# A change to a kernel

A Trainium2 kernel in raw Bass for eight cores. Each change is traced through the code before it is run; then its result is given, and at the end why.

## The inputs

From the reference program:

~~~python
kernel_name = 'mk_dlrm_tower_d1_rec_r8_9e8cac'
~~~

The reference program's inputs, by name, type and shape, before any split over the cores:

~~~text
dense_ctx: float32 [2048, 16]
ids: int32 [2048, 40]
tbl_0: float32 [12500, 32]
tbl_1: float32 [125000, 32]
tbl_2: float32 [12500, 32]
tbl_3: float32 [1250, 32]
tbl_4: float32 [125000, 32]
tbl_5: float32 [1250, 32]
tbl_6: float32 [1000, 32]
tbl_7: float32 [1250, 32]
tbl_8: float32 [1000, 32]
tbl_9: float32 [1250, 32]
tbl_10: float32 [1000, 32]
tbl_11: float32 [1000, 32]
tbl_12: float32 [1000, 32]
tbl_13: float32 [125000, 32]
tbl_14: float32 [125000, 32]
tbl_15: float32 [1000, 32]
tbl_16: float32 [12500, 32]
tbl_17: float32 [12500, 32]
tbl_18: float32 [1250, 32]
tbl_19: float32 [1000, 32]
tbl_20: float32 [12500, 32]
tbl_21: float32 [1000, 32]
tbl_22: float32 [1000, 32]
tbl_23: float32 [1000, 32]
tbl_24: float32 [125000, 32]
tbl_25: float32 [1000, 32]
tbl_26: float32 [12500, 32]
tbl_27: float32 [12500, 32]
tbl_28: float32 [125000, 32]
tbl_29: float32 [12500, 32]
tbl_30: float32 [12500, 32]
tbl_31: float32 [1000, 32]
tbl_32: float32 [1250, 32]
tbl_33: float32 [1000, 32]
tbl_34: float32 [12500, 32]
tbl_35: float32 [12500, 32]
tbl_36: float32 [1000, 32]
tbl_37: float32 [1000, 32]
tbl_38: float32 [12500, 32]
tbl_39: float32 [1000, 32]
W_top1: float32 [32, 512]
b_top1: float32 [512]
W_top2: float32 [512, 256]
b_top2: float32 [256]
W_top3: float32 [256, 1]
L0_rec_W: float32 [780, 32, 32]
L0_rec_dense_w: float32 [780, 16]
L0_rec_dense_b: float32 [16]
L0_rec_gamma: float32 [16]
L0_rec_beta: float32 [16]
~~~

## The kernel

This version passes the check below.

~~~python
from contextlib import ExitStack
import concourse.bass as bass
from concourse import mybir
F32 = mybir.dt.float32
F32R = mybir.dt.float32r
I32 = mybir.dt.int32
U16 = mybir.dt.uint16
ALU = mybir.AluOpType
ACT = mybir.ActivationFunctionType
CORES = 8
P = 128
BATCH = 2048
NB = BATCH // CORES
BT = NB // P
FIELDS = 40
E = 32
D = 16
LN_EPS = 0.001
HID1, HID2 = 512, 256
M1, M2 = HID1 // P, HID2 // P
CF = P // E
CHUNKS = FIELDS // CF
ALONE_WITH = {0: None, 2: None, 4: 2, 6: None, 8: 6}
BATCHES = [((0, 0),)]
for _J in range(1, CHUNKS):
    _slots = [(I, _J) for I in range(_J + 1)]
    if _J % 2 == 0:
        _slots.pop()
        if ALONE_WITH[_J] is not None:
            _slots += [(ALONE_WITH[_J], ALONE_WITH[_J]), (_J, _J)]
    BATCHES += [tuple(_slots[n:n + 2]) for n in range(0, len(_slots), 2)]
OPS = [[(r, I, J) for r in rs for I, J in slots if CF * I + r < CF * J + CF - 1] for slots in BATCHES for rs in ((0, 1), (2, 3))]
NO, N_BATCH = len(OPS), len(BATCHES)
FIRST_BATCH = [min(b for b in range(N_BATCH) if BATCHES[b][-1][1] == J) for J in range(CHUNKS)]
UNIT0 = [sum(len(us) for us in OPS[:o]) for o in range(NO)]
NU = sum(len(us) for us in OPS)
W_BLOCK0 = [J * (J + 1) // 2 for J in range(CHUNKS + 1)]
T_RING, PROD_RING, RED_LAG = 3, 6, 2
def tile_of(o, n):
    return (n + len(OPS[o - 1]) * (o % 2)) % CF
TILE_UNITS = [[UNIT0[o] + n for o in range(NO) for n in range(len(OPS[o])) if tile_of(o, n) == tile]
              for tile in range(CF)]
HOT_FIELDS = [6, 8, 10, 11, 12, 15, 19, 21, 22, 23, 25, 31, 33, 36, 37, 39, 3, 5, 7, 9]
GATHER_FIELDS = [f for f in range(FIELDS) if f not in HOT_FIELDS]
HOT_CHUNKS = (0, 1, 2, 4, 6)
GATHER_CHUNKS = (3, 5, 7, 8, 9)
HOT_K = {0: 8, 1: 8, 2: 8, 4: 8, 6: 10}
ONES = [(J, k) for J in HOT_CHUNKS for k in range(HOT_K[J])]
ONES_RING = 14
DVE_BEFORE = {
    (0, 0): 0, (0, 1): 0, (0, 2): 0, (0, 3): 0, (0, 4): 0, (0, 5): 0,
    (1, 0): 0, (1, 1): 0, (1, 2): 0, (1, 3): 0, (1, 4): 0, (1, 5): 0, (1, 6): 0,
    (2, 0): 2, (2, 1): 2, (2, 2): 2, (2, 3): 2, (2, 4): 2, (2, 5): 2,
    (4, 0): 4, (4, 2): 6, (4, 4): 7,
    (6, 0): 15, (6, 4): 17, (6, 8): 19,
}
ACT_ONES = [q for q, block in enumerate(ONES) if block not in DVE_BEFORE]
ROW_BLOCKS = max(HOT_K.values())
_FIELDS_OF = {J: (HOT_FIELDS[CF * HOT_CHUNKS.index(J):] if J in HOT_CHUNKS else GATHER_FIELDS[CF * GATHER_CHUNKS.index(J):])[:CF]
              for J in range(CHUNKS)}
ORDER = [f for J in range(CHUNKS) for f in _FIELDS_OF[J]]
TBL0 = {J: sum(CF * HOT_K[i] for i in HOT_CHUNKS if i < J) for J in HOT_CHUNKS}
TBL_BLOCKS = sum(CF * HOT_K[i] for i in HOT_CHUNKS)
W_CHUNKS = [0, 3, 5, 7, 8, CHUNKS]
W_PARTS = [(W_BLOCK0[a], W_BLOCK0[b]) for a, b in zip(W_CHUNKS, W_CHUNKS[1:])]
DW_CHUNKS = [0, 4, 6, 8, CHUNKS]
DW_PARTS = [(UNIT0[2 * FIRST_BATCH[a]], UNIT0[2 * FIRST_BATCH[b]] if b < CHUNKS else NU)
            for a, b in zip(DW_CHUNKS, DW_CHUNKS[1:])]
LOADS = [
    ('ids', 0), ('table', 0), ('ids', 1), ('w', 0), ('table', 1), ('ids', 2), ('table', 2), ('dw', 0), ('ident', 0),
    ('ids', 4), ('w', 1), ('gathered', 3), ('table', 4), ('ids', 6), ('dw', 1), ('w', 2),
    ('gathered', 5), ('table', 6), ('dw', 2), ('w', 3), ('gathered', 7), ('w', 4), ('dw', 3), ('const', 0),
]
ACT_COPIES = {2: 0, 4: 1}
PIECES = {b: [] for b in range(-1, N_BATCH)}
PIECES[-1] = [('pick', ONES.index((0, k))) for k in range(HOT_K[0])]
for _J in range(1, CHUNKS):
    _first, _count = FIRST_BATCH[_J - 1], FIRST_BATCH[_J] - FIRST_BATCH[_J - 1]
    if _J in GATHER_CHUNKS:
        PIECES[FIRST_BATCH[_J] - 1].append(('rows', _J))
    else:
        for _k in range(HOT_K[_J]):
            PIECES[_first + _k * _count // HOT_K[_J]].append(('pick', ONES.index((_J, _k))))
WARM_START, WARM_STATS, WARM_NORM = 22, 4, 3
def dlrm_tower(nc, dram, y_out):
    with ExitStack() as stack:
        def sb(name, shape, dt=F32):
            return stack.enter_context(nc.sbuf_tensor(name, shape, dt))
        def psum(name, shape):
            return stack.enter_context(nc.psum_tensor(name, shape, F32))
        def sem(name):
            return stack.enter_context(nc.semaphore(name))
        t_ps = psum("t_ps", [P, T_RING, 2, 2, NB])
        h_ps = psum("h_ps", [P, 512])
        plain_ps = psum("plain_ps", [P, 2, NB])
        w = sb("w", [P, W_BLOCK0[CHUNKS], P])
        dw = sb("dw", [P, NU * D])
        n_idx = len(GATHER_FIELDS) * BT
        idx = sb("idx", [P, n_idx + 2 * ROW_BLOCKS], I32)
        row_no = idx[:, n_idx:].bitcast(F32).rearrange("p (s k) -> p s k", s=2)
        x_rows = sb("x_rows", [P, len(GATHER_CHUNKS), BT, P])
        hot_ids = sb("hot_ids", [P, len(HOT_CHUNKS), CF * NB], U16)
        hot_tbl = sb("hot_tbl", [P, TBL_BLOCKS, E])
        hot_ones = sb("hot_ones", [P, ONES_RING, CF, NB])
        one = sb("one", [P, 1])
        x_cols = sb("x_cols", [P, CHUNKS, NB])
        prod = sb("prod", [P, PROD_RING, CF, NB])
        ident = sb("ident", [P, P])
        warm = sb("warm", [P, NB], F32R)
        h_sb = sb("h_sb", [P, NB])
        sel_sb = sb("sel_sb", [P, D])
        sel_t = sb("sel_t", [D, P])
        centre = sb("centre", [D, P])
        sel_c = sb("sel_c", [P, P])
        stats = sb("stats", [P, BT, 6])
        mv = sb("mv", [P, BT, 2])
        eps = sb("eps", [P, 1])
        std = sb("std", [P, BT])
        inv = sb("inv", [P, BT])
        no_use, no_use2 = sb("no_use", [P, 1]), sb("no_use2", [P, 1])
        gamma_sb = sb("gamma_sb", [P, 1])
        cat_t = sb("cat_t", [P, NB])
        y_sb = sb("y_sb", [1, NB])
        b1_sb = sb("b1_sb", [P, M1])
        spare = hot_ones[:].rearrange("p q c b -> p (q c b)")
        a1 = spare[:, 0:M1 * NB].rearrange("p (m b) -> p m b", m=M1)
        a2 = spare[:, M1 * NB:(M1 + M2) * NB].rearrange("p (m b) -> p m b", m=M2)
        scaled, normed = [spare[:, (M1 + M2 + n) * NB:(M1 + M2 + n + 1) * NB] for n in (0, 1)]
        w2_sb = spare[:, 2048:2048 + M1 * HID2].rearrange("p (m h) -> p m h", m=M1)
        w1_sb = spare[:, 3072:3072 + P]
        b2_sb = sb("b2_sb", [P, M2])
        w3_sb = sb("w3_sb", [P, M2])
        s_ids = sem("s_ids")
        s_ident_in = sem("s_ident_in")
        s_dw = [sem(f"s_dw{n}") for n in range(len(DW_PARTS))]
        s_const = sem("s_const")
        s_hot_ids = {J: sem(f"s_hot_ids{J}") for J in HOT_CHUNKS}
        s_hot_tbl = {J: sem(f"s_hot_tbl{J}") for J in HOT_CHUNKS}
        s_ones_dve = sem("s_ones_dve")
        s_ones_act = sem("s_ones_act")
        s_far = sem("s_far")
        s_one = sem("s_one")
        s_sent = sem("s_sent")
        s_picked = sem("s_picked")
        s_w = [sem(f"s_w{n}") for n in range(len(W_PARTS))]
        s_x = {J: sem(f"s_x{J}") for J in GATHER_CHUNKS}
        s_warm = sem("s_warm")
        s_plain = sem("s_plain")
        s_cols_act = sem("s_cols_act")
        s_cols_dve = sem("s_cols_dve")
        s_t = sem("s_t")
        s_prod = sem("s_prod")
        s_red = sem("s_red")
        s_ones = sem("s_ones")
        s_h = sem("s_h")
        s_z = sem("s_z")
        s_eps = sem("s_eps")
        s_stats = sem("s_stats")
        s_var = sem("s_var")
        s_inv = sem("s_inv")
        s_centre = sem("s_centre")
        s_sel_c = sem("s_sel_c")
        s_centred = sem("s_centred")
        s_scaled = sem("s_scaled")
        s_inv_cols = sem("s_inv_cols")
        s_normed = sem("s_normed")
        s_std = sem("s_std")
        s_h1 = sem("s_h1")
        s_a1_act = sem("s_a1_act")
        s_a1_dve = sem("s_a1_dve")
        s_h2 = sem("s_h2")
        s_a2_act = sem("s_a2_act")
        s_a2_dve = sem("s_a2_dve")
        s_yps = sem("s_yps")
        s_y = sem("s_y")
        s_out = sem("s_out")
        CONSTS = [(sel_sb[:], "sel"), (sel_t[:], "sel_t"), (centre[:], "centre"), (gamma_sb[:], "gamma"),
                  (cat_t[:], "ctx_in"), (w1_sb, "w1"), (b1_sb[:], "b1"), (w2_sb, "w2"),
                  (b2_sb[:], "b2"), (w3_sb[:], "w3")]
        N_CONST = len(CONSTS)
        GATHERED = 16 * BT * CF
        def slots_of(o):
            n = len(OPS[o])
            if len(BATCHES[o // 2]) == 1:
                return t_ps[:, o % T_RING, 0:n, 0, :]
            return t_ps[:, o % T_RING].rearrange("p n s b -> p (n s) b")[:, 0:n, :]
        t_banks = t_ps[:].rearrange("p o n s b -> p (o n) (s b)")
        z_ps = plain_ps[:, 0, 0:BT * D].rearrange("p (t d) -> p t d", d=D)
        sel_c_ps = plain_ps[:, 1, 0:P]
        centred_ps = t_banks[:, 0, 0:NB]
        inv_ps = t_banks[:, 1, 0:NB]
        h1_ps = [t_banks[:, 2 + m, 0:NB] for m in range(M1)]
        h2_ps = [[t_banks[:, 0, 0:P], t_banks[:, 1, 0:P]], [h_ps[:, 0:P], plain_ps[:, 0, 0:P]]]
        y_ps = [t_banks[0:1, 2, 0:P], t_banks[0:1, 3, 0:P]]
        def wait_cols(engine, n):
            if n <= len(ACT_COPIES):
                engine.wait_ge(s_cols_act, n)
            else:
                engine.wait_ge(s_cols_dve, n - len(ACT_COPIES))
        block = stack.enter_context(nc.Block())
        def load(step, n):
            if step == 'ids':
                h = HOT_CHUNKS.index(n)
                nc.sync.dma_start(hot_ids[:, h, :], dram["hot_ids"][h]).then_inc(s_hot_ids[n], 16)
            elif step == 'gathered':
                nc.sync.wait_ge(s_x[n], GATHERED)
            elif step == 'ident':
                nc.sync.dma_start(ident[:, :], dram["ident"]).then_inc(s_ident_in, 16)
            elif step == 'table':
                b0, b1 = TBL0[n], TBL0[n] + CF * HOT_K[n]
                nc.sync.dma_start(hot_tbl[:, b0:b1, :].rearrange("p b e -> p (b e)"),
                                  dram["hot_tables"][:, b0 * E:b1 * E]).then_inc(s_hot_tbl[n], 16)
            elif step == 'w':
                g0, g1 = W_PARTS[n]
                nc.sync.dma_start(w[:, g0:g1, :].rearrange("p g c -> p (g c)"), dram["w"][:, g0 * P:g1 * P]).then_inc(s_w[n], 16)
            else:
                cols = slice(DW_PARTS[n][0] * D, DW_PARTS[n][1] * D)
                nc.sync.dma_start(dw[:, cols], dram["dw"][:, cols]).then_inc(s_dw[n], 16)
        @block.sync
        def _(sp):
            for step, n in LOADS:
                if step != 'const':
                    load(step, n)
                    continue
                sp.wait_ge(s_picked, len(ONES))
                for dst, src in CONSTS:
                    sp.dma_start(dst, dram[src]).then_inc(s_const, 16)
            sp.wait_ge(s_y, BT)
            sp.dma_start(y_out, y_sb[:, :]).then_inc(s_out, 16)
            sp.wait_ge(s_out, 16)
        @block.gpsimd
        def _(pool):
            pool.wait_ge(s_ids, 16)
            for n, J in enumerate(GATHER_CHUNKS):
                for t in range(BT):
                    for c in range(CF):
                        at = (n * BT + t) * CF + c
                        if at:
                            pool.wait_ge(s_sent, at)
                        pool.indirect_dma_start(
                            x_rows[:, n, t, E * c:E * c + E], None, dram[f"tbl_{ORDER[CF * J + c]}"],
                            bass.IndirectOffsetOnAxis(ap=idx[:, at:at + 1], axis=0), engine_sem=s_sent,
                        ).then_inc(s_x[J], 16)
        @block.scalar
        def _(act):
            def copy_y(t):
                act.wait_ge(s_yps, t + 1)
                nc.scalar.activation(y_sb[:, t * P:t * P + P], y_ps[t], ACT.Copy).then_inc(s_y, 1)
            nc.scalar.dma_start(idx[:, :], dram["ids_in"]).then_inc(s_ids, 16)
            act.wait_ge(s_one, 1)
            nc.scalar.activation(no_use[:, :], one[:, :], ACT.Abs)
            act.wait_ge(s_ids, 16)
            for made, q in enumerate(ACT_ONES):
                J, k = ONES[q]
                if made in ACT_COPIES:
                    chunk = ACT_COPIES[made]
                    act.wait_ge(s_picked, ONES.index((chunk, HOT_K[chunk] - 1)) + 1)
                    nc.scalar.activation(x_cols[:, chunk, :], plain_ps[:, 0, :], ACT.Copy).then_inc(s_cols_act, 1)
                if made == 0 or ONES[ACT_ONES[made - 1]][0] != J:
                    act.wait_ge(s_hot_ids[J], 16)
                if q >= ONES_RING:
                    act.wait_ge(s_picked, q + 1 - ONES_RING)
                block = hot_ones[:, q % ONES_RING].rearrange("p c b -> p (c b)")
                nc.scalar.activation(block, hot_ids[:, HOT_CHUNKS.index(J), :], ACT.Abs,
                                     bias=row_no[:, 1, k:k + 1]).then_inc(s_far, 1)
                act.wait_ge(s_far, made + 1)
                nc.scalar.activation(block, block, ACT.Relu, bias=one[:, 0:1], scale=-1.0).then_inc(s_ones_act, 1)
            act.wait_ge(s_const, 16 * N_CONST)
            act.wait_ge(s_eps, 1)
            nc.scalar.activation(no_use2[:, :], eps[:, :], ACT.Sqrt)
            act.wait_ge(s_centre, 1)
            nc.scalar.activation(sel_c[:, :], sel_c_ps, ACT.Copy).then_inc(s_sel_c, 1)
            act.wait_ge(s_red, NO)
            nc.scalar.activation(h_sb[:, :], h_ps[:, 0:NB], ACT.Copy).then_inc(s_h, 1)
            act.wait_ge(s_var, 1)
            nc.scalar.activation(std[:, :], mv[:, :, 1], ACT.Sqrt, bias=eps[:, :]).then_inc(s_std, 1)
            for m in range(0, M1, 2):
                act.wait_ge(s_h1, m + 1)
                nc.scalar.activation(a1[:, m, :], h1_ps[m], ACT.Relu, bias=b1_sb[:, m:m + 1]).then_inc(s_a1_act, 1)
            for t in range(BT):
                act.wait_ge(s_h2, M2 * t + 1)
                nc.scalar.activation(a2[:, 0, t * P:t * P + P], h2_ps[t][0], ACT.Relu,
                                     bias=b2_sb[:, 0:1]).then_inc(s_a2_act, 1)
                if t:
                    copy_y(t - 1)
            copy_y(BT - 1)
        @block.vector
        def _(dve):
            nc.vector.memset(one[:, :], 1.0).then_inc(s_one, 1)
            nc.vector.memset(warm[:, :].bitcast(F32), 1.0).then_inc(s_warm, 1)
            nc.vector.memset(h_ps[:, 0:NB], 1.0).then_inc(s_ones, 1)
            nc.vector.memset(eps[:, :], LN_EPS).then_inc(s_eps, 1)
            def ones(q):
                J, k = ONES[q]
                if k == 0:
                    dve.wait_ge(s_hot_ids[J], 16)
                if q >= ONES_RING:
                    dve.wait_ge(s_picked, q + 1 - ONES_RING)
                nc.vector.tensor_scalar(hot_ones[:, q % ONES_RING].rearrange("p c b -> p (c b)"),
                                        hot_ids[:, HOT_CHUNKS.index(J), :], row_no[:, 0, k:k + 1], None,
                                        ALU.is_equal).then_inc(s_ones_dve, 1)
            dve.wait_ge(s_ids, 16)
            for o, units in enumerate(OPS):
                n, J = len(units), units[-1][2]
                for block, before in DVE_BEFORE.items():
                    if before == o:
                        ones(ONES.index(block))
                if o == 2 * FIRST_BATCH[J]:
                    if J >= len(ACT_COPIES):
                        if J in GATHER_CHUNKS:
                            dve.wait_ge(s_plain, GATHER_CHUNKS.index(J) + 1)
                        else:
                            dve.wait_ge(s_picked, ONES.index((J, HOT_K[J] - 1)) + 1)
                        nc.vector.tensor_copy(x_cols[:, J, :], plain_ps[:, 0, :]).then_inc(s_cols_dve, 1)
                    wait_cols(dve, J + 1)
                dve.wait_ge(s_t, o + 1)
                if o >= PROD_RING:
                    dve.wait_ge(s_red, o + 1 - PROD_RING)
                if units[0][2] == J:
                    xj = x_cols[:, J, :].rearrange("p (u b) -> p u b", u=1).to_broadcast([P, n, NB])
                    nc.vector.tensor_tensor(prod[:, o % PROD_RING, 0:n, :], slots_of(o), xj, ALU.mult).then_inc(s_prod, 1)
                    continue
                other = units[0][2]
                for u in range(0, n, 2):
                    last = nc.vector.tensor_tensor(prod[:, o % PROD_RING, u:u + 2, :], slots_of(o)[:, u:u + 2, :],
                                                   x_cols[:, other:J + 1:J - other, :], ALU.mult)
                last.then_inc(s_prod, 1)
            dve.wait_ge(s_z, 1)
            for t in range(BT):
                last = nc.vector.bn_stats(stats[:, t, :], z_ps[:, t, :])
            last.then_inc(s_stats, 1)
            dve.wait_ge(s_stats, 1)
            for t in range(BT):
                last = nc.vector.bn_aggr(mv[:, t, :], stats[:, t, :])
            last.then_inc(s_var, 1)
            dve.wait_ge(s_const, 16 * N_CONST)
            dve.wait_ge(s_centred, 1)
            nc.vector.tensor_scalar(scaled, centred_ps, gamma_sb[:, 0:1], None, ALU.mult).then_inc(s_scaled, 1)
            dve.wait_ge(s_std, 1)
            nc.vector.reciprocal(inv[:, :], std[:, :]).then_inc(s_inv, 1)
            dve.wait_ge(s_scaled, 1)
            dve.wait_ge(s_inv_cols, 1)
            nc.vector.tensor_tensor(normed, inv_ps, scaled, ALU.mult).then_inc(s_normed, 1)
            for m in range(1, M1, 2):
                dve.wait_ge(s_h1, m + 1)
                nc.vector.tensor_scalar(a1[:, m, :], h1_ps[m], b1_sb[:, m:m + 1], 0.0, ALU.add, ALU.max).then_inc(s_a1_dve, 1)
            for t in range(BT):
                dve.wait_ge(s_h2, M2 * t + 2)
                nc.vector.tensor_scalar(a2[:, 1, t * P:t * P + P], h2_ps[t][1], b2_sb[:, 1:2], 0.0, ALU.add,
                                        ALU.max).then_inc(s_a2_dve, 1)
        @block.tensor
        def _(pe):
            def keep_up(n, spare):
                for _ in range(n):
                    nc.tensor.matmul(spare, warm[:, 0:P], warm[:, :], start=True, stop=True)
            def pick(q):
                J, k = ONES[q]
                if k == 0:
                    pe.wait_ge(s_hot_tbl[J], 16)
                    if J:
                        wait_cols(pe, J)
                if (J, k) in DVE_BEFORE:
                    pe.wait_ge(s_ones_dve, sum(block in DVE_BEFORE for block in ONES[:q + 1]))
                else:
                    pe.wait_ge(s_ones_act, ACT_ONES.index(q) + 1)
                for c in range(CF):
                    last = nc.tensor.matmul(plain_ps[E * c:E * c + E, 0, :], hot_tbl[:, TBL0[J] + c * HOT_K[J] + k, :],
                                            hot_ones[:, q % ONES_RING, c, :], start=(k == 0), stop=(k == HOT_K[J] - 1),
                                            tile_position=(0, E * c))
                last.then_inc(s_picked, 1)
            def rows(J):
                if J == GATHER_CHUNKS[0]:
                    pe.wait_ge(s_ident_in, 16)
                wait_cols(pe, J)
                pe.wait_ge(s_x[J], GATHERED)
                for t in range(BT):
                    last = nc.tensor.transpose(plain_ps[:, 0, t * P:t * P + P], x_rows[:, GATHER_CHUNKS.index(J), t, :],
                                               ident[:, :])
                last.then_inc(s_plain, 1)
            def interact(b):
                slots = BATCHES[b]
                J, newest = slots[-1][1], max(I for I, _ in slots)
                pair = (2 * b, 2 * b + 1)
                for n, (first, _) in enumerate(W_PARTS):
                    if b == FIRST_BATCH[J] and W_BLOCK0[J] == first:
                        pe.wait_ge(s_w[n], 16)
                wait_cols(pe, newest + 1)
                for slot, of in enumerate(slots):
                    for o in pair:
                        if slot == 0 and o >= T_RING:
                            pe.wait_ge(s_prod, o + 1 - T_RING)
                        for r in [r for r, I, J_of in OPS[o] if (I, J_of) == of]:
                            rows = slice(E * r, E * r + E)
                            last = nc.tensor.matmul(t_ps[:, o % T_RING, r % 2, slot, :], w[rows, W_BLOCK0[of[1]] + of[0], :],
                                                    x_cols[rows, of[0], :], start=True, stop=True, tile_position=(E * r, 0))
                        if slot == len(slots) - 1:
                            last.then_inc(s_t, 1)
            def reduce(o):
                pe.wait_ge(s_prod, o + 1)
                if o == 0:
                    pe.wait_ge(s_ones, 1)
                for part, (first, _) in enumerate(DW_PARTS):
                    if UNIT0[o] == first:
                        pe.wait_ge(s_dw[part], 16)
                for n in range(len(OPS[o])):
                    u, tile = UNIT0[o] + n, tile_of(o, n)
                    last = nc.tensor.matmul(h_ps[E * tile:E * tile + D, 0:NB], dw[:, u * D:u * D + D],
                                            prod[:, o % PROD_RING, n, :], start=(u == TILE_UNITS[tile][0]),
                                            stop=(u == TILE_UNITS[tile][-1]), tile_position=(0, E * tile))
                last.then_inc(s_red, 1)
            def pieces(b):
                for piece, n in PIECES[b]:
                    if piece == 'pick':
                        pick(n)
                    else:
                        rows(n)
            pe.wait_ge(s_warm, 1)
            keep_up(WARM_START, plain_ps[:, 1, :])
            for b in range(N_BATCH):
                if b == 0:
                    pieces(-1)
                interact(b)
                if b >= RED_LAG:
                    reduce(2 * (b - RED_LAG))
                    reduce(2 * (b - RED_LAG) + 1)
                pieces(b)
            pe.wait_ge(s_const, 16 * N_CONST)
            wait_cols(pe, CHUNKS)
            nc.tensor.matmul(sel_c_ps, sel_t[:, :], centre[:, :], start=True, stop=True).then_inc(s_centre, 1)
            for o in range(2 * (N_BATCH - RED_LAG), NO):
                reduce(o)
            def output(t):
                for m in range(M2):
                    pe.wait_ge(s_a2_dve if m else s_a2_act, t + 1)
                    last = nc.tensor.matmul(y_ps[t], w3_sb[:, m:m + 1], a2[:, m, t * P:t * P + P],
                                            start=(m == 0), stop=(m == M2 - 1))
                last.then_inc(s_yps, 1)
            def first_layer(m, values, start):
                rows = slice(2 * D * m, 2 * D * m + 2 * D)
                return nc.tensor.matmul(h1_ps[m], w1_sb[rows, :], values[rows, :], start=start, stop=not start,
                                        tile_position=(2 * D * m, 0))
            for m in range(M1):
                first_layer(m, cat_t, True)
            pe.wait_ge(s_sel_c, 1)
            pe.wait_ge(s_h, 1)
            for t in range(BT):
                last = nc.tensor.matmul(z_ps[:, t, :], h_sb[:, t * P:t * P + P], sel_sb[:, :], start=True, stop=True)
            last.then_inc(s_z, 1)
            nc.tensor.matmul(centred_ps, sel_c[:, :], h_sb[:, :], start=True, stop=True).then_inc(s_centred, 1)
            keep_up(WARM_STATS, h_ps[:, NB:2 * NB])
            pe.wait_ge(s_inv, 1)
            for t in range(BT):
                last = nc.tensor.matmul(inv_ps[:, t * P:t * P + P], inv[:, t:t + 1].to_broadcast([P, P]), ident[:, :],
                                        start=True, stop=True)
            last.then_inc(s_inv_cols, 1)
            keep_up(WARM_NORM, h_ps[:, NB:2 * NB])
            pe.wait_ge(s_normed, 1)
            for m in range(M1):
                first_layer(m, normed, False).then_inc(s_h1, 1)
            for t in range(BT):
                rows = slice(t * P, t * P + P)
                for q in range(M1):
                    if t == 0:
                        pe.wait_ge(s_a1_dve if q % 2 else s_a1_act, q // 2 + 1)
                    for m in range(M2):
                        last = nc.tensor.matmul(h2_ps[t][m], w2_sb[:, q, m * P:m * P + P], a1[:, q, rows],
                                                start=(q == 0), stop=(q == M1 - 1))
                        if q == M1 - 1:
                            last.then_inc(s_h2, 1)
                if t:
                    output(t - 1)
            output(BT - 1)
def kernel(**inputs):
    import numpy as np
    from concourse.bass_utils import run_bass_kernel_spmd
    nc = bass.Bass("TRN2", target_bir_lowering=False)
    x = {n: np.ascontiguousarray(a) for n, a in inputs.items()}
    assert all(x[f"tbl_{f}"].shape[0] <= P * HOT_K[J] for J in HOT_CHUNKS for f in _FIELDS_OF[J])
    ids = x["ids"][:, ORDER].reshape(CORES, BT, P, CHUNKS, CF)
    low = np.ascontiguousarray(ids).view(np.uint16)[..., 0::2]
    low = low.reshape(CORES, BT, P, CHUNKS, CF)
    hot_ids = low[:, :, :, list(HOT_CHUNKS)].transpose(0, 3, 4, 1, 2).reshape(CORES, len(HOT_CHUNKS), 1, CF * NB)
    hot_ids = np.repeat(hot_ids, P, axis=2)
    ids = ids[:, :, :, list(GATHER_CHUNKS)].transpose(0, 2, 3, 1, 4).reshape(CORES, P, len(GATHER_FIELDS) * BT)
    beta = np.broadcast_to(x["L0_rec_beta"].reshape(D, 1), (CORES, D, NB))
    ctx = np.tile(np.concatenate([beta, x["dense_ctx"].reshape(CORES, NB, D).transpose(0, 2, 1)], axis=1), (1, M1, 1))
    pair = {}
    for i in range(FIELDS):
        for j in range(i + 1, FIELDS):
            pair[i, j] = len(pair)
    w = np.zeros((CF, E, W_BLOCK0[CHUNKS], CF, E), np.float32)
    dw_units = np.zeros((CF, NU, D), np.float32)
    for o, units in enumerate(OPS):
        for n, (r, I, J) in enumerate(units):
            for c in range(CF):
                if CF * I + r < CF * J + c:
                    a, b = ORDER[CF * I + r], ORDER[CF * J + c]
                    p = pair[min(a, b), max(a, b)]
                    w[r, :, W_BLOCK0[J] + I, c] = x["L0_rec_W"][p] if a < b else x["L0_rec_W"][p].T
                    dw_units[c, UNIT0[o] + n] = x["L0_rec_dense_w"][p]
    dw = np.repeat(dw_units.reshape(CF, NU * D), E, axis=0)
    hot_tables = np.zeros((TBL_BLOCKS, P, E), np.float32)
    for J in HOT_CHUNKS:
        for c, f in enumerate(_FIELDS_OF[J]):
            rows = np.zeros((HOT_K[J] * P, E), np.float32)
            rows[:x[f"tbl_{f}"].shape[0]] = x[f"tbl_{f}"]
            b0 = TBL0[J] + c * HOT_K[J]
            hot_tables[b0:b0 + HOT_K[J]] = rows.reshape(HOT_K[J], P, E)
    hot_tables = hot_tables.transpose(1, 0, 2).reshape(P, TBL_BLOCKS * E)
    row_no = np.arange(P * ROW_BLOCKS, dtype=np.float32).reshape(ROW_BLOCKS, P).T
    row_no = np.ascontiguousarray(np.concatenate([row_no, -row_no], axis=1))
    sel = np.zeros((P, D), np.float32)
    for r in range(CF):
        sel[E * r:E * r + D] = np.eye(D, dtype=np.float32)
    sel[D] = x["L0_rec_dense_b"]
    centre, gamma = np.zeros((D, P), np.float32), np.zeros((P, 1), np.float32)
    for m in range(M1):
        centre[:, 2 * D * m:2 * D * m + D] = np.eye(D) - 1 / D
        gamma[2 * D * m:2 * D * m + D, 0] = x["L0_rec_gamma"].reshape(D)
    shared = {
        **{f"tbl_{f}": x[f"tbl_{f}"] for f in GATHER_FIELDS}, "hot_tables": hot_tables,
        "w": w.reshape(P, -1), "dw": dw, "sel": sel, "sel_t": sel.T, "centre": centre,
        "gamma": gamma,
        "w1": x["W_top1"].reshape(2 * D, M1, P).transpose(1, 0, 2).reshape(P, P), "b1": x["b_top1"].reshape(M1, P).T,
        "w2": x["W_top2"].reshape(M1, P, HID2).transpose(1, 0, 2), "b2": x["b_top2"].reshape(M2, P).T,
        "w3": x["W_top3"].reshape(M2, P).T, "ident": np.eye(P, dtype=np.float32),
    }
    shared = {n: np.ascontiguousarray(a) for n, a in shared.items()}
    by_core = [{**shared, "ids_in": np.ascontiguousarray(np.concatenate([ids[c], row_no.view(np.int32)], axis=1)),
                "hot_ids": np.ascontiguousarray(hot_ids[c]), "ctx_in": np.ascontiguousarray(ctx[c])}
               for c in range(CORES)]
    dram = {n: nc.dram_tensor(f"{n}_dram", a.shape, mybir.dt.from_np(a.dtype), kind="ExternalInput").ap()
            for n, a in by_core[0].items()}
    y = nc.dram_tensor("y", (1, NB), F32, kind="ExternalOutput").ap()
    dlrm_tower(nc, dram, y)
    r = run_bass_kernel_spmd(nc, [{f"{n}_dram": a for n, a in arrays.items()} for arrays in by_core],
                             core_ids=list(range(CORES)))
    return np.concatenate([r.results[c]["y"].reshape(NB, 1) for c in range(CORES)])
~~~

## The check

Each version is built for the chip and then run in the instruction-level simulator with its race detector on. The run must end, and the outputs must be finite and agree with the reference within bounds. A version can fail by a data race, a semaphore race, a deadlock, NaN or inf, wrong values, a read of memory that it has not written, or a refusal by the build. The simulator fills memory that was never written with NaN and refuses most reads of bytes that still belong to an earlier tile.

## Change 1, to the kernel above

~~~diff
--- before.py
+++ after.py
@@ -50,7 +50,7 @@
 DVE_BEFORE = {
     (0, 0): 0, (0, 1): 0, (0, 2): 0, (0, 3): 0, (0, 4): 0, (0, 5): 0,
     (1, 0): 0, (1, 1): 0, (1, 2): 0, (1, 3): 0, (1, 4): 0, (1, 5): 0, (1, 6): 0,
-    (2, 0): 2, (2, 1): 2, (2, 2): 2, (2, 3): 2, (2, 4): 2, (2, 5): 2,
+    (2, 0): 0, (2, 1): 0, (2, 2): 0, (2, 3): 0, (2, 4): 0, (2, 5): 0,
     (4, 0): 4, (4, 2): 6, (4, 4): 7,
     (6, 0): 15, (6, 4): 17, (6, 8): 19,
 }
@@ -67,21 +67,22 @@
 DW_PARTS = [(UNIT0[2 * FIRST_BATCH[a]], UNIT0[2 * FIRST_BATCH[b]] if b < CHUNKS else NU)
             for a, b in zip(DW_CHUNKS, DW_CHUNKS[1:])]
 LOADS = [
-    ('ids', 0), ('table', 0), ('ids', 1), ('w', 0), ('table', 1), ('ids', 2), ('table', 2), ('dw', 0), ('ident', 0),
+    ('ids', 0), ('table', 0), ('ids', 1), ('table', 1), ('w', 0), ('ids', 2), ('table', 2), ('dw', 0), ('ident', 0),
     ('ids', 4), ('w', 1), ('gathered', 3), ('table', 4), ('ids', 6), ('dw', 1), ('w', 2),
     ('gathered', 5), ('table', 6), ('dw', 2), ('w', 3), ('gathered', 7), ('w', 4), ('dw', 3), ('const', 0),
 ]
-ACT_COPIES = {2: 0, 4: 1}
+ACT_COPIES = {3: 0, 5: 1}
 PIECES = {b: [] for b in range(-1, N_BATCH)}
-PIECES[-1] = [('pick', ONES.index((0, k))) for k in range(HOT_K[0])]
-for _J in range(1, CHUNKS):
+PIECES[-1] = [('pick', ONES.index((J, k))) for J in (0, 1) for k in range(HOT_K[J])]
+PIECES[0] = [('pick', ONES.index((2, k))) for k in range(HOT_K[2])]
+for _J in range(3, CHUNKS):
     _first, _count = FIRST_BATCH[_J - 1], FIRST_BATCH[_J] - FIRST_BATCH[_J - 1]
     if _J in GATHER_CHUNKS:
         PIECES[FIRST_BATCH[_J] - 1].append(('rows', _J))
     else:
         for _k in range(HOT_K[_J]):
             PIECES[_first + _k * _count // HOT_K[_J]].append(('pick', ONES.index((_J, _k))))
-WARM_START, WARM_STATS, WARM_NORM = 22, 4, 3
+WARM_START, WARM_STATS, WARM_NORM = 30, 4, 3
 def dlrm_tower(nc, dram, y_out):
     with ExitStack() as stack:
         def sb(name, shape, dt=F32):
@@ -192,6 +193,8 @@
         h1_ps = [t_banks[:, 2 + m, 0:NB] for m in range(M1)]
         h2_ps = [[t_banks[:, 0, 0:P], t_banks[:, 1, 0:P]], [h_ps[:, 0:P], plain_ps[:, 0, 0:P]]]
         y_ps = [t_banks[0:1, 2, 0:P], t_banks[0:1, 3, 0:P]]
+        def picked_ps(J):
+            return t_ps[:, 2, 0, 0, :] if J == 1 else plain_ps[:, 0, :]
         def wait_cols(engine, n):
             if n <= len(ACT_COPIES):
                 engine.wait_ge(s_cols_act, n)
@@ -255,7 +258,7 @@
                 if made in ACT_COPIES:
                     chunk = ACT_COPIES[made]
                     act.wait_ge(s_picked, ONES.index((chunk, HOT_K[chunk] - 1)) + 1)
-                    nc.scalar.activation(x_cols[:, chunk, :], plain_ps[:, 0, :], ACT.Copy).then_inc(s_cols_act, 1)
+                    nc.scalar.activation(x_cols[:, chunk, :], picked_ps(chunk), ACT.Copy).then_inc(s_cols_act, 1)
                 if made == 0 or ONES[ACT_ONES[made - 1]][0] != J:
                     act.wait_ge(s_hot_ids[J], 16)
                 if q >= ONES_RING:
@@ -357,14 +360,14 @@
                 J, k = ONES[q]
                 if k == 0:
                     pe.wait_ge(s_hot_tbl[J], 16)
-                    if J:
-                        wait_cols(pe, J)
+                    if J >= 2:
+                        wait_cols(pe, 1 if J == 2 else J)
                 if (J, k) in DVE_BEFORE:
                     pe.wait_ge(s_ones_dve, sum(block in DVE_BEFORE for block in ONES[:q + 1]))
                 else:
                     pe.wait_ge(s_ones_act, ACT_ONES.index(q) + 1)
                 for c in range(CF):
-                    last = nc.tensor.matmul(plain_ps[E * c:E * c + E, 0, :], hot_tbl[:, TBL0[J] + c * HOT_K[J] + k, :],
+                    last = nc.tensor.matmul(picked_ps(J)[E * c:E * c + E, :], hot_tbl[:, TBL0[J] + c * HOT_K[J] + k, :],
                                             hot_ones[:, q % ONES_RING, c, :], start=(k == 0), stop=(k == HOT_K[J] - 1),
                                             tile_position=(0, E * c))
                 last.then_inc(s_picked, 1)
~~~

### Trace

**Step 1. The hunks.**
- `DVE_BEFORE`: chunk 2's six DVE one-hot blocks move from before op 2 to before op 0 (`hot_ones` ring, `s_ones_dve`, `s_picked`).
- `LOADS`: ('table', 1) goes ahead of ('w', 0) on the SP queue.
- `ACT_COPIES` becomes {3: 0, 5: 1} (place of the two ACT copies, `s_cols_act`).
- `PIECES`: chunk 1's picks join list -1, chunk 2's go to list 0, and the loop starts at 3.
- `WARM_START` goes from 22 to 30 (`plain_ps[:, 1]`).
- `picked_ps(J)`: chunk 1 accumulates in `t_ps[:, 2, 0, 0, :]`. The ACT copy and `pick` use it.
- `pick`: no column wait for J = 1, `wait_cols(pe, 1)` for J = 2.

**Step 2. Numbers.** ONES has q 0-7 for chunk 0, 8-15 for 1, 16-23 for 2, 24-31 for 4 and 32-41 for 6. DVE makes 0-5, 8-14, 16-21, then 24, 26, 28 and so on. `ACT_ONES` begins 6, 7, 15, 22, 23, 25. FIRST_BATCH is 0, 1, 2, 3, 5, 8 and on. `t_ps` has 512 fp32 per (ring, n) pair, so it takes six banks: ring slot 0 has 0-1, slot 1 has 2-3, slot 2 has 4-5. `h_ps` is bank 6 and `plain_ps` bank 7. `picked_ps(1)` is the first half of bank 4.

**Step 3. Can the DVE block before op 0 for ever?** Its ring wait is `s_picked >= q + 1 - 14`: q 14 needs 1, q 16 needs 3, q 21 needs 8. PE's list -1 picks 0-15. Picks 0-5 need `s_ones_dve` 1-6, which DVE gives before any ring wait. Picks 6 and 7 need `s_ones_act` 1 and 2, made by ACT with no `s_picked` wait. So `s_picked` reaches 8 without anything later from DVE, and q 21 is released.
Picks 8-14 need counts 7-13, and q 14 asks only for one pick. Pick 15 needs `s_ones_act` 3, which is made = 2 on ACT: q 15 waits for `s_picked` 2, and no copy stands before it, because the first copy is at made = 3. List -1 finishes.

**Step 4. ACT from made = 3 on.** Copy of chunk 0 waits for `ONES.index((0, 7)) + 1` = 8. Then q 22 waits for 9 and q 23 for 10, both reached within list -1. At made = 5 the copy of chunk 1 waits for 16, the end of list -1. Then q 25 waits for 12. In PE, `interact(0)` calls `wait_cols(pe, 1)`, met by the first copy. Picks 22 and 23 in `pieces(0)` need `s_ones_act` 4 and 5, made before the chunk 1 copy. Those ACT waits need only `s_picked` values at or under 16, so no ring of waits closes here.

**Step 5. Is the count order of the semaphores still right?** `s_ones_dve` for pick q counts DVE blocks in ONES[:q+1]. DVE walks the dict in order with all 19 at op 0, the same order as ONES: q 16 gets 14, q 21 gets 19, q 24 gets 20. `s_picked` has one incrementer, PE, in program order. `s_cols_act` has ACT alone and the two copies go 0 then 1. Each wait has a unique set of increments.

**Step 6. Ring reuse.** q 16 overwrites slot 2 after `s_picked` 3, so pick 2 has read it. q 20 on slot 6 was last written by ACT (q 6); `s_picked` 7 means that PE waited for ACT's second activation and then read. q 22 (ACT) on slot 8 was DVE's q 8; `s_picked` 9 covers it. q 28 on slot 0 follows q 14 and waits for 15. Each reuse is ordered through PE.

**Step 7. Is bank 7 overwritten before chunk 0 is copied?** Picks 8-15 now run without a column wait, and they write bank 4, not bank 7. The next bank 7 write is pick 16, whose `k == 0` branch runs `wait_cols(pe, 1)`, that is `s_cols_act >= 1`: chunk 0's copy has ended. The ACT read of bank 7 meets no PE write, since the warm-up matmuls come before every pick in the PE stream, and the Trainium skill's TensorE page has matmuls complete in program order.
The next user, `rows(3)` in PIECES[2], waits with `wait_cols(pe, 3)`, so `s_cols_dve >= 1`. DVE's copy of chunk 2 at op 4 waits for `s_picked` 24.

**Step 8. Is bank 4 free for chunk 1, and when is it taken back?** The picks come first; nothing has written `t_ps` yet. Ops 0 and 1 write banks 0, 1 and 2. DVE reads banks 0-1 through `slots_of(0)` and bank 2 through `slots_of(1)`. None touches bank 4 while ACT reads it. Op 2 in `interact(1)` is the first to reuse banks 4-5. For slot 0 with o = 2 there is no `s_prod` wait, as 2 < T_RING. What holds it is `wait_cols(pe, newest + 1)` with newest = 1, hence `s_cols_act >= 2`: the chunk 1 copy out of bank 4 has completed. That one wait also covers `x_cols[:, 1]` as an operand. No collision.

**Step 9. Accumulation bits.** The PSUM page says `first_mm` clears the whole bank over the quadrants written. Chunk 1's four column tiles each take their own quadrant, start at k = 0 and add through k = 7, with no other group in bank 4 between. Chunk 2's group in bank 7 runs within `pieces(0)` uninterrupted. `keep_up` there comes only before the first pick. `interact(0)` now falls between the groups, in other banks. Sums stay right.
Row tiles: op 2's r = 0 goes to bank 4 and r = 1 to bank 5, so two row tiles do not share a bank; the earlier full-row picks were complete before ACT read them.

**Step 10. DVE from op 0 to op 5.** Op 0 needs `s_cols_act` 1 and `s_t` 1. Op 2 (J = 1): 1 < 2, so no copy, only `wait_cols(dve, 2)`. PE `interact(1)` needs `s_prod` 1 for o = 3, given by op 0. Op 4 copies chunk 2 from `plain_ps` after 24 picks, which sit before `interact(1)` in the PE stream. `interact(2)` has newest 1 and waits for `s_prod` 2 and 3, from ops 1 and 2. `reduce(0)` needs `s_prod` 1. No cycle.

**Step 11. Later pieces and loads.** Chunk 4: first 3, count 2, k 0-3 in list 3, 4-7 in list 4, as before. Its DVE blocks before ops 4, 6 and 7 wait for picks 11, 13 and 15, already past. Every hot chunk's picks appear once: 0 and 1 in -1, 2 in 0, 4 and 6 by the loop. The SP order puts all of chunks 0-2's ids and tables before ('gathered', 3), so nothing in Steps 3-4 depends on Pool. `w` part 0 is still awaited at b = 0. DVE waits on `s_hot_ids[1]` and `[2]` at their k = 0; ACT waits when J changes at made 2, 3 and 5.

**Step 12. Legality.** `picked_ps(J)[E * c:E * c + E, :]` slices a [128, 256] access pattern, starting at partition 32c, matching tile position (0, 32c). Its output of 256 fp32 stays inside one bank. ACT reads PSUM fp32. No new memory is allocated, and eight more warm-up matmuls overwrite the same `plain_ps[:, 1]`.

**Step 13. Weighing.** No fault was found. The riskiest access is op 2's write of bank 4 over chunk 1's picked columns, with no `s_prod` wait; `wait_cols(pe, newest + 1)` closes it. Second is pick 16 over chunk 0's columns, closed by `wait_cols(pe, 1 if J == 2 else J)`. The forecast is that the version passes.

Verdict before the run: it passes the check (chance of passing: 94 in 100).

### Result

The version passed the check. It also gave the right result on a Trainium2 chip.

## Why change 1 passed

A near version failed with a data race:

~~~text
PsumBankConflict: PSUM bank conflict (core 0): Activation READ(plain_ps) and the earlier PE WRITE(plain_ps) both use PSUM bank 7, partitions 0-31, and nothing orders them: the earlier instruction is PE instruction #71 and engine Activation is only synchronized with PE instructions through #62.
Prior Instruction I-655 :  PE Matmult out=[dt.float32@plain_ps_set+256:[[512, 32], [1, 256]]] in=[dt.float32@hot_ones_set+10240:[[14336, 128], [1, 256]], dt.float32@hot_tbl_set+1088:[[5376, 128], [1, 32]]] start_tensor_calc=False stop_tensor_calc=False tile_size=(128, 32) tile_position=(0, 0) 
[cut]
~~~

From that version to this one (the hunks that bear on the fault; 2 others are left out):

~~~diff
--- before.py
+++ after.py
@@ -194,4 +194,6 @@
         h2_ps = [[t_banks[:, 0, 0:P], t_banks[:, 1, 0:P]], [h_ps[:, 0:P], plain_ps[:, 0, 0:P]]]
         y_ps = [t_banks[0:1, 2, 0:P], t_banks[0:1, 3, 0:P]]
+        def picked_ps(J):
+            return t_ps[:, 2, 0, 0, :] if J == 1 else plain_ps[:, 0, :]
         def wait_cols(engine, n):
             if n <= len(ACT_COPIES):
@@ -257,5 +259,5 @@
                     chunk = ACT_COPIES[made]
                     act.wait_ge(s_picked, ONES.index((chunk, HOT_K[chunk] - 1)) + 1)
-                    nc.scalar.activation(x_cols[:, chunk, :], plain_ps[:, chunk % 2, :], ACT.Copy).then_inc(s_cols_act, 1)
+                    nc.scalar.activation(x_cols[:, chunk, :], picked_ps(chunk), ACT.Copy).then_inc(s_cols_act, 1)
                 if made == 0 or ONES[ACT_ONES[made - 1]][0] != J:
                     act.wait_ge(s_hot_ids[J], 16)
@@ -360,5 +362,5 @@
                     pe.wait_ge(s_hot_tbl[J], 16)
                     if J >= 2:
-                        wait_cols(pe, J - 1)
+                        wait_cols(pe, 1 if J == 2 else J)
                 if (J, k) in DVE_BEFORE:
                     pe.wait_ge(s_ones_dve, sum(block in DVE_BEFORE for block in ONES[:q + 1]))
@@ -366,5 +368,5 @@
                     pe.wait_ge(s_ones_act, ACT_ONES.index(q) + 1)
                 for c in range(CF):
-                    last = nc.tensor.matmul(plain_ps[E * c:E * c + E, J % 2, :], hot_tbl[:, TBL0[J] + c * HOT_K[J] + k, :],
+                    last = nc.tensor.matmul(picked_ps(J)[E * c:E * c + E, :], hot_tbl[:, TBL0[J] + c * HOT_K[J] + k, :],
                                             hot_ones[:, q % ONES_RING, c, :], start=(k == 0), stop=(k == HOT_K[J] - 1),
                                             tile_position=(0, E * c))
~~~

The change lets PE pick chunk 1 without waiting for the copy of chunk 0. That could most easily break in the bank that ACT reads for chunk 0.

The near version put chunk 1 in `plain_ps[:, J % 2, :]`, which is the other half of the same bank 7. The message's PE write has output `plain_ps_set+256`, ones offset 10240 (slot 10, so q = 10) and table offset 1088 (block 34 = 32 + 2). It is therefore pick (1, 2), c = 0. By count, 30 warm-up matmuls plus 8 picks of 4 give #62, exactly what ACT's `s_picked` wait for 8 covers. Pick 10 starts at #71, so ACT's read of chunk 0 and this write are unordered.

In the passing version `picked_ps` sends chunk 1 to `t_ps[:, 2, 0, 0, :]`, bank 4, for both the matmul and ACT's copy. Bank 7 is next written by pick 16, behind `wait_cols(pe, 1 if J == 2 else J)`. Bank 4 is reused by op 2 behind `wait_cols(pe, newest + 1)`, with newest = 1.

The rule is in the PSUM skill page and the message: two engines on one bank and quadrant need an order, even at disjoint columns.

The trace in hindsight. The forecast was right. Step 7 decided it, with step 8 for the borrowed bank: "Picks 8-15 now run without a column wait, and they write bank 4, not bank 7" is exactly the difference that the near version's message exposes. Recounted: 19 DVE blocks at op 0, copies waiting for 8 and 16 picks, ring waits of 3 for q 16 and 8 for q 21, first batches 0, 1, 2, 3, 5, 8. All agree with the code. The pass bears out steps 3, 4 and 10 on deadlock and step 9 on the sums in the simulator, and the chip run gave the right result too. No step rested on left-out lines.

To carry over. When a change lets PE start the next accumulation before another engine has copied out the last, check that the two lie in different PSUM banks, not merely in different columns. Then find the wait before each bank's next write.
